# Start-up schedule of the first input block: gating of the early loads on the SP queue and filler matmuls on TensorE

A Trainium2 kernel in raw Bass, reviewed for correctness before it was run.

## The reference

~~~python
import numpy as np
import jax
import jax.numpy as jnp
def _softmax(x, axis=-1):
    return jax.nn.softmax(x, axis=axis)
def _gelu(x):
    return jax.nn.gelu(x, approximate=True)
def _silu(x):
    return jax.nn.silu(x)
def _sigmoid(x):
    return jax.nn.sigmoid(x)
def _layernorm(x, axis=-1, eps=1e-05):
    m = jnp.mean(x, axis=axis, keepdims=True)
    v = jnp.var(x, axis=axis, keepdims=True)
    return (x - m) / jnp.sqrt(v + eps)
def _scatter_add(tgt, idx, src, axis=0):
    return tgt.at[idx].add(src)
def _segment_sum(src, seg, n):
    return jax.ops.segment_sum(src, seg, n)
kernel_name = 'mk_cond_resid_d1_seqx_r4_2056f0'
def setup_inputs(seed: int=0):
    np.random.seed(seed)
    _w = jnp.asarray
    def _rec_inputs():
        import jax
        import jax.numpy as jnp
        _rk = jax.random.key(seed)
        x = -0.000125 + 0.9999 * jax.random.normal(jax.random.fold_in(_rk, 1), (32, 256, 256), jnp.float32)
        _lenS = 256 - jax.random.randint(jax.random.fold_in(_rk, 7), (32,), 0, max(1, 256 // 4) + 1, jnp.int32)
        _lenS2 = 256 - jax.random.randint(jax.random.fold_in(_rk, 8), (32,), 0, max(1, 256 // 4) + 1, jnp.int32)
        itok_B_0_15 = jax.random.randint(jax.random.fold_in(_rk, 11), (32,), 0, 16, jnp.int32)
        return (x, itok_B_0_15)
    x, itok_B_0_15 = _rec_inputs()
    def _L0_cond_setup():
        import jax, jax.numpy as jnp
        import numpy as np
        B, N, DIM = (32, 256, 256)
        HID = 1024
        PART = 64
        OUT = 256
        SHARED = OUT - PART
        E = 16
        key = jax.random.key(seed)
        ks = jax.random.split(key, 8)
        s = 0.02
        return {'x': jax.random.normal(ks[0], (B, N, DIM), dtype=jnp.float32), 'indices': jax.random.randint(ks[1], (B,), 0, E, dtype=jnp.int64), 'fc1_w': jax.random.normal(ks[2], (HID, DIM), dtype=jnp.float32) * s, 'fc1_b': jnp.zeros((HID,), dtype=jnp.float32), 'fc2_w': jax.random.normal(ks[3], (SHARED, HID), dtype=jnp.float32) * s, 'fc2_b': jnp.zeros((SHARED,), dtype=jnp.float32), 'experts_w': jax.random.normal(ks[4], (E, PART, HID), dtype=jnp.float32) * s, 'experts_b': jnp.zeros((E, PART), dtype=jnp.float32)}
    _L0_cond_all = _L0_cond_setup()
    _L0_cond_in = {k: v for k, v in _L0_cond_all.items() if k in ('fc1_w', 'fc1_b', 'fc2_w', 'fc2_b', 'experts_w', 'experts_b')}
    del _L0_cond_all
    return {'x': x, 'itok_B_0_15': itok_B_0_15, 'L0_cond_fc1_w': _L0_cond_in['fc1_w'], 'L0_cond_fc1_b': _L0_cond_in['fc1_b'], 'L0_cond_fc2_w': _L0_cond_in['fc2_w'], 'L0_cond_fc2_b': _L0_cond_in['fc2_b'], 'L0_cond_experts_w': _L0_cond_in['experts_w'], 'L0_cond_experts_b': _L0_cond_in['experts_b']}
def reference(x, itok_B_0_15, L0_cond_fc1_w, L0_cond_fc1_b, L0_cond_fc2_w, L0_cond_fc2_b, L0_cond_experts_w, L0_cond_experts_b):
    import jax
    import jax.numpy as jnp
    def _L0_cond_ref(x, indices, fc1_w, fc1_b, fc2_w, fc2_b, experts_w, experts_b):
        import jax, jax.numpy as jnp
        import numpy as np
        B, N, DIM = (32, 256, 256)
        HID = 1024
        PART = 64
        OUT = 256
        SHARED = OUT - PART
        E = 16
        h = jax.nn.gelu(jnp.einsum('bnd,hd->bnh', x, fc1_w) + fc1_b, approximate=False)
        shared = jnp.einsum('bnh,sh->bns', h, fc2_w) + fc2_b
        We = experts_w[indices]
        be = experts_b[indices]
        expert_x = jnp.einsum('bnh,bph->bnp', h, We) + be[:, None, :]
        return jnp.concatenate([shared, expert_x], axis=-1)
    x = x + _L0_cond_ref(x, itok_B_0_15, L0_cond_fc1_w, L0_cond_fc1_b, L0_cond_fc2_w, L0_cond_fc2_b, L0_cond_experts_w, L0_cond_experts_b)
    return x
_drawn_inputs = setup_inputs
def setup_inputs(seed=0):
    import zlib
    import numpy as np
    out = dict(_drawn_inputs(seed))
    spreads = {'L0_cond_fc1_b': (0.0, 0.1), 'L0_cond_fc2_b': (0.0, 0.1), 'L0_cond_experts_b': (0.0, 0.1)}
    factors = {}
    for name, (base, spread) in spreads.items():
        noise = np.random.default_rng([zlib.crc32(name.encode()), seed]).standard_normal(out[name].shape)
        drawn = base * np.exp(spread * noise) if base else spread * noise
        out[name] = jnp.asarray(drawn.astype(out[name].dtype))
    for name, factor in factors.items():
        out[name] = (out[name] * factor).astype(out[name].dtype)
    return out
~~~

## The kernel before

This version passed the check below.

Parts that the change does not touch are left out, as marked.

~~~python
from contextlib import ExitStack
import concourse.bass as bass
from concourse import mybir
FP32 = mybir.dt.float32
FP32R = mybir.dt.float32r
BF16 = mybir.dt.bfloat16
ALU = mybir.AluOpType
ACT = mybir.ActivationFunctionType
HI, LO = 0, 1
A, B = 0, 1
def cond_mlp_residual(nc, x, index, fc1_w, fc1_b, fc2_w, fc2_b, experts_w, experts_b, out):
    P = 128
    ROWS, SEQ, DIM = x.shape
    HID = fc1_w.shape[0]
    SHARED = fc2_w.shape[0]
    E, PART = experts_w.shape[0], experts_w.shape[1]
    OUT = SHARED + PART
    R = 2
    T = SEQ // P
    TILES = R * T
    TOK = TILES * P
    BLOCKS = ROWS // R
    D = DIM // P
    K = HID // P
    HALF = K // 2
    GROUPS = 2
    PLAIN = 2
    PAIRS = K // 2
    BANK = 512
    GELUS = 4
    SLOTS = 6
    WARM = 12
    W_A11, W_A12, W_A22, W_S1, W_S2, W_S3, W_S4, W_A21 = range(8)
    X_B11, X_B21, X_B22, X_T1, X_T2, X_T3, X_T4 = range(7)
    S_ORDER = (0, 1, 3, 2)
    BANK_A, BANK_B, BANK_C = (0, 1), 2, 3
    S = 32
    Q = P // S
    XJ = DIM // Q
    HJ = HID // Q
    PA = PART // S
    SA = SHARED // S
    M = TOK // S
    x_blocks = x.rearrange("(n b) (t p) d -> n p (b t) d", b=R, p=P)
    out_blocks = out.rearrange("(n b) (t p) d -> n p (b t) d", b=R, p=P)
    x_pieces = x.rearrange("(n b) (m r) (q j) -> n q r (b m) j", b=R, r=S, q=Q)
    w1_halves = fc1_w.rearrange("(q h p) d -> h p q d", q=Q, p=P)
    w1_pieces = fc1_w.rearrange("(m r) (q j) -> q r m j", r=S, q=Q)
    w2_v = fc2_w.rearrange("(a r) (q j) -> q r a j", r=S, q=Q)
    ctx = ExitStack()
    with ctx:
        def sbuf(name, shape, dtype=FP32):
            return ctx.enter_context(nc.sbuf_tensor(name, shape, dtype))
        def psum(name, shape):
            return ctx.enter_context(nc.psum_tensor(name, shape, FP32))
        def sem(name):
            return ctx.enter_context(nc.semaphore(name))
        w1t = sbuf("w1t", [P, 8, 2, HALF * P], FP32R)
        w2t = sbuf("w2t", [P, 2, K, PART + SHARED + PART], FP32R)
        xt = sbuf("xt", [P, 2, 7, 2, SEQ], FP32R)
        ht = sbuf("ht", [P, SLOTS, 2, 2, TOK], FP32R)
        gelu = sbuf("gelu", [P, GELUS, 2, TOK])
        work = sbuf("work", [P, 4096])
        b_rows = sbuf("b_rows", [P, BANK])
        w1_in = sbuf("w1_in", [P, K, DIM])
        w2_piece = sbuf("w2_piece", [P, SA, HJ])
        resid = sbuf("resid", [P, 2, TILES, DIM])
        pieces = sbuf("pieces", [P, 4, M * XJ])
        bias = sbuf("bias", [P, SHARED])
        e_bias = sbuf("e_bias", [P, 2, R, PART])
        ident = sbuf("ident", [P, P])
        warm_in = sbuf("warm_in", [P, P])
        b1_in = sbuf("b1_in", [K, P])
        b1 = sbuf("b1", [P, K])
        index_sb = sbuf("index_sb", [1, ROWS], mybir.dt.int32)
        upper = work[:, 0:1024].rearrange("p (j t) -> p j t", j=2)
        s1 = work[:, 1024:1536].rearrange("p (j t) -> p j t", j=2)
        s5 = work[:, 1536:2048].rearrange("p (j t) -> p j t", j=2)
        c22 = work[:, 2048:2560].rearrange("p (j t) -> p j t", j=2)
        v_sum = work[:, 2560:3072].rearrange("p (j t) -> p j t", j=2)
        t_sum = work[:, 3072:4096].rearrange("p (o t) -> p o t", o=4)
        w1_piece = work[:, 0:2048].rearrange("p (q k j) -> p q k j", q=Q, k=K)
        s_in = w1_in.rearrange("p k d -> p (k d)").rearrange("p (s q i c) -> p s q i c", s=4, q=Q, c=S)
        x_slot, e_slot = (2, 0), (1, 3)
        fc1_ps = psum("fc1_ps", [P, 4, BANK])
        acc_ps = psum("acc_ps", [P, 2, BANK])
        tr_ps = psum("tr_ps", [P, 2, BANK])
        xt_plain = [xt[:, n, 0:4, :, :].rearrange("p (d v) h t -> p d v (h t)", d=D)
                    for n in range(PLAIN)]
        xt0 = xt_plain[0]
        x0_loaded = [sem(f"x0_loaded{b}") for b in range(R)]
        x_loaded = [sem(f"x_loaded{n}") for n in range(2)]
        xp_loaded = [sem(f"xp_loaded{n}") for n in range(2)]
        e_loaded = [sem(f"e_loaded{n}") for n in range(2)]
        be_loaded = [sem(f"be_loaded{n}") for n in range(2)]
        stored = [sem(f"stored{n}") for n in range(2)]
        w1_loaded = [sem(f"w1_loaded{n}") for n in range(2)]
        w1p_loaded = sem("w1p_loaded")
        w2_loaded = sem("w2_loaded")
        b1_loaded = sem("b1_loaded")
        b2_loaded = sem("b2_loaded")
        index_loaded = sem("index_loaded")
        ident_zeroed = sem("ident_zeroed")
        ident_ready = sem("ident_ready")
        gelu_loaded = sem("gelu_loaded")
        x0_tr = sem("x0_tr")
        w1_tr = sem("w1_tr")
        b1_tr = sem("b1_tr")
        conv_filled = sem("conv_filled")
        p1_filled = sem("p1_filled")
        p2_filled = sem("p2_filled")
        p5_filled = sem("p5_filled")
        p6_filled = sem("p6_filled")
        p3_filled = sem("p3_filled")
        p7_filled = sem("p7_filled")
        p4_filled = sem("p4_filled")
        fc2_done = sem("fc2_done")
        tile_filled = sem("tile_filled")
        x0_hi = sem("x0_hi")
        x1_hi = sem("x1_hi")
        w1_hi = sem("w1_hi")
        s_hi = sem("s_hi")
        w2_hi = sem("w2_hi")
        e_hi = sem("e_hi")
        xb_hi = sem("xb_hi")
        xt_hi = sem("xt_hi")
        conv_gelu = sem("conv_gelu")
        s1_copied = sem("s1_copied")
        s5_copied = sem("s5_copied")
        b_copied = sem("b_copied")
        up_gelu = sem("up_gelu")
        c21_gelu = sem("c21_gelu")
        c22_gelu = sem("c22_gelu")
        h_hi = sem("h_hi")
        warm_ready = sem("warm_ready")
        b1_ready = sem("b1_ready")
        x0_lo = sem("x0_lo")
        x1_lo = sem("x1_lo")
        w1_lo = sem("w1_lo")
        s_sq = sem("s_sq")
        s_lo = sem("s_lo")
        plain_lo = sem("plain_lo")
        w2_sq = sem("w2_sq")
        w2_lo = sem("w2_lo")
        e_sq = sem("e_sq")
        e_lo = sem("e_lo")
        x_sq = sem("x_sq")
        t_added = sem("t_added")
        xb_lo = sem("xb_lo")
        c11_added = sem("c11_added")
        v_added = sem("v_added")
        c12_added = sem("c12_added")
        c22_added = sem("c22_added")
        drained = sem("drained")
        s_added = sem("s_added")
        h_lo = sem("h_lo")
        xt_lo = sem("xt_lo")
        resid_ready = sem("resid_ready")
        def group(n, g):
            return GROUPS * (n - PLAIN) + g
        def pair_at(t, half):
            return PAIRS * PLAIN + 2 * t + half
        def wait_h_lo(engine, q):
            if PAIRS <= q < PAIRS + 2:
                engine.wait_ge(plain_lo, q - PAIRS + 1)
            else:
                engine.wait_ge(h_lo, q + 1 if q < PAIRS else q - 1)
        def chunk_of(q, j):
            return 2 * (q % PAIRS) + j
        def s_bank(s):
            return (S_ORDER.index(s) + 1) % 2
        def additions(b):
            return 2 - b
        def drained_at(n, b, t):
            if n == 0:
                return 2 + b
            per_tile = 1 if n == LAST and b == 1 else 2 * additions(b)
            return 3 + 12 * (n - 1) + 8 * b + per_tile * (t + 1)
        def fc2_end(n, b, r):
            if n == 0:
                return r + 1
            late = (2 if b == 0 else -1) if n == LAST and r >= 2 else 0
            return PAIRS + R * PAIRS * (n - 1) + PAIRS * b + r + late + 1
        def tile_at(n, b):
            return 1 if n == 0 else R * (n - 1) + b + 2
        def acc_bank(n, b, t):
            return fc1_ps[:, BANK_B + t, :] if n == LAST and b == 0 else acc_ps[:, t, :]
        def fc2_columns(b):
            return slice(b * PART, b * PART + OUT)
        def expert_columns(v, b):
            return w2t[:, v, :, b * OUT:b * OUT + PART]
        def both_columns(v, half):
            return w2t[:, v, half * HALF:(half + 1) * HALF, :]\
                .rearrange("p k (s c) -> p s k c", c=PART)[:, 0:1 + OUT // PART:OUT // PART]
        def both_rows(half):
            return tr_ps[:, half, :].rearrange("p (k b c) -> p b k c", k=HALF, b=R)
        LAST = BLOCKS - 1
        LAST_T = group(LAST, GROUPS - 1)
        def feature_chunk(rows, d):
            return rows.rearrange("p (c d) -> p d c", d=D)[:, d, :]
        def bank(i):
            return fc1_ps[:, i, :].rearrange("p (j t) -> p j t", j=2)
        def load_w1(queue, half):
            queue.dma_start(w1_in[:, half * HALF:(half + 1) * HALF, :], w1_halves[half])\
                .then_inc(w1_loaded[half], 16)
        def w1_ps(half, d):
            return acc_ps[:, d, :] if half == 0 else fc1_ps[:, 2 + d, :]
        def x0_row(v, b):
            return xt0[:, :, v, b * SEQ:(b + 1) * SEQ]
        def x0_bank(b):
            return tr_ps[:, b, :].rearrange("p (d t) -> p d t", d=D)
        block = ctx.enter_context(nc.Block())
        @block.sync
        def _(sp):
            def load_experts(n):
                par = n % 2
                numbers = [sp.value_load(index_sb[0:1, R * n + b:R * n + b + 1],
                                         min_val=0, max_val=E - 1) for b in range(R)]
                dst = pieces[:, e_slot[par], :].rearrange("p (a j) -> p a j", j=HJ)
                for b, e in enumerate(numbers):
                    rows = experts_w[bass.ds(e, 1), :, :].rearrange(
                        "o (a r) (q j) -> q r (o a) j", r=S, q=Q)
                    for q in range(Q):
                        sp.dma_start(dst[S * q:S * (q + 1), PA * b:PA * (b + 1), :], rows[q])\
                            .then_inc(e_loaded[par], 16)
                return numbers
            def load_expert_bias(n, numbers):
                par = n % 2
                for b, e in enumerate(numbers):
                    sp.dma_start(e_bias[:, par, b, :],
                                 experts_b[bass.ds(e, 1), :].to_broadcast([P, PART]))\
                        .then_inc(be_loaded[par], 16)
            def load_x(n):
                sp.dma_start(resid[:, n % 2, :, :], x_blocks[n]).then_inc(x_loaded[n % 2], 16)
            def load_x_pieces(n):
                dst = pieces[:, x_slot[n % 2], :].rearrange("p (m j) -> p m j", m=M)
                for q in range(Q):
                    sp.dma_start(dst[S * q:S * (q + 1), :, :], x_pieces[n][q])\
                        .then_inc(xp_loaded[n % 2], 16)
            def store(n, b):
                sp.wait_ge(drained, drained_at(n, b, T - 1))
                ts = slice(b * T, (b + 1) * T)
                sp.dma_start(out_blocks[n][:, ts, :], resid[:, n % 2, ts, :])\
                    .then_inc(stored[n % 2], 16)
            def load_w1_pieces():
                for q in range(Q):
                    sp.dma_start(w1_piece[S * q:S * (q + 1), :, :, :]
                                 .rearrange("p q k j -> p (q k) j"), w1_pieces[q])\
                        .then_inc(w1p_loaded, 16)
            def load_x0(b):
                ts = slice(b * T, (b + 1) * T)
                sp.dma_start(resid[:, 0, ts, :], x_blocks[0][:, ts, :]).then_inc(x0_loaded[b], 16)
            load_x0(0)
            sp.wait_ge(x0_loaded[0], 16)
            load_x0(1)
            load_w1(sp, 1)
            for q in range(Q):
                sp.dma_start(w2_piece[S * q:S * (q + 1), :, :], w2_v[q]).then_inc(w2_loaded, 16)
            sp.wait_ge(index_loaded, 16)
            numbers = load_experts(0)
            load_x_pieces(1)
            load_expert_bias(0, numbers)
            load_x_pieces(2)
            numbers = load_experts(1)
            load_w1_pieces()
            sp.dma_start(bias[:, :], fc2_b.rearrange("(o n) -> o n", o=1).to_broadcast([P, SHARED]))\
                .then_inc(b2_loaded, 16)
            load_expert_bias(1, numbers)
            load_x(1)
            sp.wait_ge(x_sq, D)
            load_x_pieces(3)
            sp.wait_ge(e_sq, R)
            numbers = load_experts(2)
            sp.wait_ge(x_sq, 2 * D)
            load_x_pieces(4)
            sp.wait_ge(resid_ready, 4)
            load_expert_bias(2, numbers)
            store(0, 0)
            for n in range(PLAIN, BLOCKS):
                if n + 3 <= LAST:
                    sp.wait_ge(x_sq, D * (n + 1))
                    load_x_pieces(n + 3)
                store(n - 2, 1)
                sp.wait_ge(stored[n % 2], 16 * R * (n // 2))
                load_x(n)
                if n + 1 <= LAST:
                    sp.wait_ge(e_sq, R * n)
                    numbers = load_experts(n + 1)
                    sp.wait_ge(resid_ready, 4 * n)
                    load_expert_bias(n + 1, numbers)
                store(n - 1, 0)
            store(LAST - 1, 1)
            store(LAST, 0)
            for t in range(T):
                sp.wait_ge(drained, drained_at(LAST, 1, t))
                sp.dma_start(out_blocks[LAST][:, T + t, :], resid[:, LAST % 2, T + t, :])\
                    .then_inc(stored[LAST % 2], 16)
            for par in range(2):
                sp.wait_ge(stored[par], 16 * (R * (BLOCKS // 2) + (par == LAST % 2)))
        @block.gpsimd
        def _(pool):
            def residual(n, b):
                par = n % 2
                if n == 0:
                    pool.wait_ge(x0_loaded[b], 16)
                    pool.wait_ge(x0_tr, R)
                else:
                    pool.wait_ge(x_loaded[par], 16 * ((n + 1) // 2))
                pool.wait_ge(b2_loaded, 16)
                pool.wait_ge(be_loaded[par], 16 * R * (n // 2 + 1))
                rows = resid[:, par, b * T:(b + 1) * T, :]
                nc.gpsimd.tensor_tensor(
                    rows[:, :, 0:SHARED], rows[:, :, 0:SHARED],
                    bias[:, :].unsqueeze(1).to_broadcast([P, T, SHARED]),
                    ALU.add).then_inc(resid_ready, 1)
                nc.gpsimd.tensor_tensor(
                    rows[:, :, SHARED:OUT], rows[:, :, SHARED:OUT],
                    e_bias[:, par, b, :].unsqueeze(1).to_broadcast([P, T, PART]),
                    ALU.add).then_inc(resid_ready, 1)
            def pair_lo(q):
                slot = q % SLOTS
                pool.wait_ge(h_hi, q + 1)
                nc.gpsimd.tensor_tensor(
                    ht[:, slot, LO, :, :].rearrange("p k t -> p (k t)"),
                    gelu[:, q % GELUS, :, :].rearrange("p k t -> p (k t)"),
                    ht[:, slot, HI, :, :].rearrange("p k t -> p (k t)").bitcast(FP32),
                    ALU.subtract).then_inc(h_lo, 1)
            def x_sums_lo(n):
                pool.wait_ge(xt_hi, n - 1)
                nc.gpsimd.tensor_tensor(
                    xt[:, n % 2, X_T1:X_T4 + 1, LO, :], t_sum,
                    xt[:, n % 2, X_T1:X_T4 + 1, HI, :].bitcast(FP32),
                    ALU.subtract).then_inc(xt_lo, 1)
            def weight_rows(part, d):
                rows = w1_piece.rearrange("p q (h l i) (c d) -> p l d (q h) i c", h=2, l=2, d=D)
                return rows[:, part, d]
            def made(s):
                return s_in[:, s].rearrange("p q (h i) c -> p (q h) i c", h=2)
            def weight_sum(s, in0, in1, op):
                nc.gpsimd.tensor_tensor(made(s), in0, in1, op).then_inc(s_added, 1)
            nc.gpsimd.memset(ident[:, :], 0.0).then_inc(ident_zeroed, 1)
            pool.wait_ge(ident_zeroed, 1)
            nc.gpsimd.affine_select(out=ident[:, :], in_=ident[:, :], compare_op=ALU.not_equal,
                                    fill=1.0, base=0, pattern=[[-1, P]], channel_multiplier=1)\
                .then_inc(ident_ready, 1)
            for r in range(PAIRS):
                pair_lo(r)
            x_sums_lo(PLAIN)
            pool.wait_ge(w1p_loaded, 16 * Q)
            pool.wait_ge(w1_tr, 2 * D)
            weight_sum(0, weight_rows(1, 0), weight_rows(1, 1), ALU.add)
            pool.wait_ge(s_added, 1)
            weight_sum(1, made(0), weight_rows(0, 0), ALU.subtract)
            pool.wait_ge(s_added, 2)
            weight_sum(3, weight_rows(0, 1), made(1), ALU.subtract)
            weight_sum(2, weight_rows(0, 0), weight_rows(1, 0), ALU.subtract)
            for b in range(R):
                residual(0, b)
            for r in range(2, PAIRS):
                pair_lo(PAIRS + r)
            for b in range(R):
                residual(1, b)
            for n in range(PLAIN, BLOCKS):
                for g in range(GROUPS):
                    t = group(n, g)
                    if t > 0:
                        pair_lo(pair_at(t - 1, 0))
                        pair_lo(pair_at(t - 1, 1))
                    if g == 0 and n + 1 <= LAST:
                        x_sums_lo(n + 1)
                    if g == 1:
                        for b in range(R):
                            residual(n, b)
            pair_lo(pair_at(LAST_T, 0))
            pair_lo(pair_at(LAST_T, 1))
        @block.scalar
        def _(act):
            def x0_high(b):
                act.wait_ge(x0_tr, b + 1)
                nc.scalar.activation(x0_row(HI, b), x0_bank(b), ACT.Copy).then_inc(x0_hi, 1)
            def w1_slots(half, d, v):
                cols = slice(2 * half * P, (2 * half + 2) * P)
                if d == 0:
                    return w1t[:, W_A11:W_A21 + 1:W_A21 - W_A11, v, cols]
                return w1t[:, W_A12:W_A22 + 1, v, cols]
            def w1_high(half, d):
                act.wait_ge(w1_tr, D * half + d + 1)
                src = w1_ps(half, d).rearrange("p (l c) -> p l c", l=2)
                nc.scalar.activation(w1_slots(half, d, HI), src, ACT.Copy).then_inc(w1_hi, 1)
# ... lines 390 to 878 left out
                add_c22(t)
            drain(LAST - 1, 1)
            experts_square(LAST, 1)
            experts_low(LAST, 1)
            drain(LAST, 0)
            drain_last()
        @block.tensor
        def _(pe):
            def transposes(dst, tiles):
                for c, tile in enumerate(tiles):
                    last = nc.tensor.transpose(dst[:, c * P:(c + 1) * P], tile, ident[:, :])
                return last
            def warm(times):
                bits = warm_in[:, :].bitcast(BF16)
                for _ in range(times):
                    nc.tensor.matmul(fc1_ps[:, 2, 0:2 * P], bits[:, 0:P], bits,
                                     start=True, stop=True)
            def x0_banks(b):
                pe.wait_ge(x0_loaded[b], 16)
                transposes(tr_ps[:, b, :], [feature_chunk(resid[:, 0, b * T + t, :], d)
                                            for d in range(D) for t in range(T)]).then_inc(x0_tr, 1)
            def w1_bank(half, d):
                dst = w1_ps(half, d).rearrange("p (k q c) -> p q k c", q=Q, c=S)
                for q in range(Q):
                    last = nc.tensor.transpose(
                        dst[:, q], feature_chunk(w1_in[:, half * HALF + q, :], d), ident[:, :])
                return last
            def conv_operand(j, d, v):
                m = 2 * (j // 4) + j % 2
                slot = ((W_A11, W_A12), (W_A21, W_A22))[j // 2 % 2][d]
                return w1t[:, slot, v, m * P:(m + 1) * P]
            def conv_chunk(c):
                k = chunk_of(c // 2, c % 2)
                if 2 <= c < 4:
                    pe.wait_ge(w1_lo, c + 1)
                if c >= 4:
                    pe.wait_ge(conv_gelu, c - 3)
                terms = [(d, w, v) for d in range(D) for w, v in ((HI, HI), (HI, LO), (LO, HI))]
                for at, (d, w, v) in enumerate(terms):
                    last = nc.tensor.matmul(fc1_ps[:, c % 4, :], conv_operand(k, d, w),
                                            xt_plain[c // K][:, d, v, :],
                                            start=(at == 0), stop=(at == len(terms) - 1))
                last.then_inc(conv_filled, 1)
            def first(c, b, d, w, v):
                return nc.tensor.matmul(fc1_ps[:, c, b * SEQ:(b + 1) * SEQ], conv_operand(c, d, w),
                                        xt0[:, d, v, b * SEQ:(b + 1) * SEQ],
                                        start=(b == 0 and d == 0 and w == v), stop=True,
                                        skip_group_check=True)
            def product(n, g, dst, w, o, fresh):
                for j in range(2):
                    ms = slice((2 * g + j) * P, (2 * g + j + 1) * P)
                    for at, (wv, xv) in enumerate(((HI, HI), (HI, LO), (LO, HI))):
                        last = nc.tensor.matmul(
                            fc1_ps[:, dst, j * SEQ:(j + 1) * SEQ], w1t[:, w, wv, ms],
                            xt[:, n % 2, o, xv, :], start=(fresh and j == 0 and at == 0),
                            stop=True, skip_group_check=True)
                return last
            def product4(t):
                n, g = t // 2 + PLAIN, t % 2
                pe.wait_ge(c22_added, t + 1)
                product(n, g, BANK_A[t % 2], W_A22, X_T4, False).then_inc(p4_filled, 1)
            def fc2_first(r, first, count):
                for u in range(first, first + count):
                    t, j = u // 2, u % 2
                    b = t // T
                    k = chunk_of(r, j)
                    if u == 0:
                        wait_h_lo(pe, r)
                        if r % 2 == 0:
                            pe.wait_ge(e_lo, r // 2 + 1)
                        if r == 0:
                            pe.wait_ge(w2_lo, 4)
                    ts = slice(t * P, (t + 1) * P)
                    dst = acc_ps[:, b, (t % T) * OUT:(t % T + 1) * OUT]
                    for at, (v, w) in enumerate(((HI, HI), (HI, LO), (LO, HI))):
                        last = nc.tensor.matmul(
                            dst, ht[:, r, v, j, ts], w2t[:, w, k, fc2_columns(b)],
                            start=(r == 0 and u % (2 * T) == 0 and at == 0), stop=True,
                            skip_group_check=True)
                    if u == 7:
                        last.then_inc(fc2_done, 1)
                    elif r == PAIRS - 1 and u == 3:
                        last.then_inc(tile_filled, 1)
            def fc2(n, b, r):
                q = PAIRS * n + r
                wait_h_lo(pe, q)
                if n == 1 and b == 0 and r % 2 == 0:
                    pe.wait_ge(e_lo, 3 + r // 2)
                elif n > 1 and r == 0:
                    pe.wait_ge(e_lo, R * n + b + 1)
                for u in range(2 * T):
                    j, t = u // T, u % T
                    k = chunk_of(q, j)
                    if r == 0 and j == 0 and not (n == LAST and b == 0):
                        if b == 1 and n == LAST:
                            pe.wait_ge(drained, drained_at(n - 1, 1, t))
                        elif n == 1 and b == 0:
                            pe.wait_ge(drained, drained_at(0, t, 0))
                        else:
                            pe.wait_ge(drained, drained_at(n - (1 - b), 1 - b, t))
                    ts = slice((b * T + t) * P, (b * T + t + 1) * P)
                    acc = acc_bank(n, b, t)
                    nc.tensor.matmul(acc.rearrange("p (v o) -> p v o", v=2),
                                     ht[:, q % SLOTS, HI, j, ts], w2t[:, :, k, fc2_columns(b)],
                                     start=(k == 0), stop=True, skip_group_check=True)
                    last = nc.tensor.matmul(acc[:, OUT:2 * OUT],
                                            ht[:, q % SLOTS, LO, j, ts],
                                            w2t[:, HI, k, fc2_columns(b)],
                                            start=False, stop=True, skip_group_check=True)
                    if u == 3:
                        last.then_inc(fc2_done, 1)
                    elif r == PAIRS - 1 and u == 2:
                        last.then_inc(tile_filled, 1)
            def fc2_last(t, r):
                q = PAIRS * LAST + r
                wait_h_lo(pe, q)
                if r == 0:
                    pe.wait_ge(e_lo, R * LAST + 2)
                    pe.wait_ge(drained, drained_at(LAST - 1, 1, t))
                ts = slice((T + t) * P, (T + t + 1) * P)
                for j in range(2):
                    k = chunk_of(q, j)
                    for v, w in ((HI, HI), (HI, LO), (LO, HI)):
                        last = nc.tensor.matmul(acc_ps[:, t, 0:OUT], ht[:, q % SLOTS, v, j, ts],
                                                w2t[:, w, k, fc2_columns(1)],
                                                start=(k == 0 and v == HI and w == HI), stop=True,
                                                skip_group_check=True)
                if t == T - 1 and r != 2:
                    last.then_inc(fc2_done, 1)
                elif r == PAIRS - 1:
                    last.then_inc(tile_filled, 1)
            pe.wait_ge(warm_ready, 1)
            warm(WARM)
            pe.wait_ge(ident_ready, 1)
            x0_banks(0)
            pe.wait_ge(w1_loaded[0], 16)
            for d in range(D):
                w1_bank(0, d).then_inc(w1_tr, 1)
            x0_banks(1)
            pe.wait_ge(b1_loaded, 16)
            nc.tensor.transpose(fc1_ps[:, 3, 0:K], b1_in[:, :], ident[0:K, 0:K]).then_inc(b1_tr, 1)
            pe.wait_ge(x0_hi, 1)
            for d in range(D):
                pe.wait_ge(w1_hi, d + 1)
                for c in range(2):
                    first(c, 0, d, HI, HI)
                pe.wait_ge(x0_lo, 1)
                for c in range(2):
                    first(c, 0, d, HI, LO)
            for d in range(D):
                pe.wait_ge(w1_lo, d + 1)
                for c in range(2):
                    first(c, 0, d, LO, HI)
            pe.wait_ge(w1_loaded[1], 16)
            pe.wait_ge(b1_ready, 1)
            for d in range(D):
                w1_bank(1, d).then_inc(w1_tr, 1)
            pe.wait_ge(x0_hi, 2)
            for c in range(2):
                for w, v in ((HI, HI), (LO, HI), (HI, LO)):
                    if v == LO:
                        pe.wait_ge(x0_lo, 2)
                    for d in range(D):
                        last = first(c, 1, d, w, v)
                last.then_inc(conv_filled, 1)
            conv_chunk(2)
            conv_chunk(3)
            pe.wait_ge(w1_lo, 4)
            conv_chunk(4)
            conv_chunk(5)
            conv_chunk(6)
            conv_chunk(7)
            fc2_first(0, 0, 8)
            pe.wait_ge(x1_lo, D)
            conv_chunk(K)
            for at in range(6):
                fc2_first(1 + at // 2, at % 2 * 4, 4)
                conv_chunk(K + 1 + at)
            conv_chunk(2 * K - 1)
            for n in range(PLAIN, BLOCKS):
                for g in range(GROUPS):
                    t = group(n, g)
                    a = BANK_A[t % 2]
                    if t > 0:
                        product4(t - 1)
                    if g == 0:
                        pe.wait_ge(xb_lo, 2 * (n - 1))
                    if t >= 2:
                        pe.wait_ge(c21_gelu, 2 * (t - 1))
                    else:
                        pe.wait_ge(conv_gelu, PLAIN * K - 3 + t)
                    product(n, g, a, W_A11, X_B11, True).then_inc(p1_filled, 1)
                    if t == 0:
                        fc2(n - 1, g, 0)
                    if t > 0:
                        pe.wait_ge(c12_added, t)
                    else:
                        pe.wait_ge(conv_gelu, PLAIN * K)
                    product(n, g, BANK_C, W_A12, X_B21, True).then_inc(p2_filled, 1)
                    if g == 0:
                        pe.wait_ge(xt_lo, n - 1)
                    if t > 0:
                        pe.wait_ge(s5_copied, t)
                    else:
                        pe.wait_ge(s_lo, 1)
                    product(n, g, BANK_B, W_S1, X_T1, True).then_inc(p5_filled, 1)
                    if t > 0:
                        fc2(n - 1, g, 0)
                    pe.wait_ge(s1_copied, t + 1)
                    if t == 0:
                        pe.wait_ge(s_lo, 2)
                    product(n, g, a, W_S2, X_T2, False).then_inc(p6_filled, 1)
                    fc2(n - 1, g, 1)
                    pe.wait_ge(c11_added, t + 1)
                    if t == 0:
                        pe.wait_ge(s_lo, 3)
                    product(n, g, BANK_C, W_S4, X_B22, True).then_inc(p3_filled, 1)
                    fc2(n - 1, g, 2)
                    pe.wait_ge(v_added, t + 1)
                    if t == 0:
                        pe.wait_ge(s_lo, 4)
                    product(n, g, a, W_S3, X_T3, False).then_inc(p7_filled, 1)
                    fc2(n - 1, g, 3)
            product4(LAST_T)
            pe.wait_ge(s5_copied, LAST_T + 1)
            pe.wait_ge(c12_added, LAST_T + 1)
            fc2(LAST, 0, 0)
            fc2(LAST, 0, 1)
            for r in range(2):
                for t in range(T):
                    fc2_last(t, r)
            fc2(LAST, 0, 2)
            fc2(LAST, 0, 3)
            for t in range(T):
                for r in range(2, PAIRS):
                    fc2_last(t, r)
_INS = ["x", "itok_B_0_15", "L0_cond_fc1_w", "L0_cond_fc1_b", "L0_cond_fc2_w", "L0_cond_fc2_b",
        "L0_cond_experts_w", "L0_cond_experts_b"]
def kernel(**inputs):
    import numpy as np
    import concourse.bacc as bacc
    from concourse.bass_utils import run_bass_kernel_spmd
    nc = bacc.Bacc("TRN2", target_bir_lowering=False, num_devices=1)
    arrays, args = {}, []
    for name in _INS:
        a = np.ascontiguousarray(inputs[name])
        arrays[f"in_{name}"] = a
        args.append(nc.dram_tensor(f"in_{name}", a.shape, mybir.dt.from_np(a.dtype),
                                   kind="ExternalInput").ap())
    out = nc.dram_tensor("out", arrays["in_x"].shape, FP32, kind="ExternalOutput").ap()
    cond_mlp_residual(nc, *args, out)
    r = run_bass_kernel_spmd(nc, [arrays], core_ids=[0])
    return r.results[0]["out"]
~~~

## The change

The change tightens the start of the kernel. The second half of x block 0 is queued once the first half has begun to complete, rather than after it has fully landed, so that the two transfers overlap while the first keeps its head start. TensorE runs `FILL` extra dummy matmuls after the first x transposes, so the array stays active while it waits for the first half of fc1's weights. No arithmetic result is meant to change.

~~~diff
--- before.py
+++ after.py
@@ -28,9 +28,9 @@
     PAIRS = K // 2
     BANK = 512
     GELUS = 4
     SLOTS = 6
-    WARM = 12
+    WARM, FILL = 12, 4
     W_A11, W_A12, W_A22, W_S1, W_S2, W_S3, W_S4, W_A21 = range(8)
     X_B11, X_B21, X_B22, X_T1, X_T2, X_T3, X_T4 = range(7)
     S_ORDER = (0, 1, 3, 2)
     BANK_A, BANK_B, BANK_C = (0, 1), 2, 3
@@ -250,9 +250,9 @@
             def load_x0(b):
                 ts = slice(b * T, (b + 1) * T)
                 sp.dma_start(resid[:, 0, ts, :], x_blocks[0][:, ts, :]).then_inc(x0_loaded[b], 16)
             load_x0(0)
-            sp.wait_ge(x0_loaded[0], 16)
+            sp.wait_ge(x0_loaded[0], 2)
             load_x0(1)
             load_w1(sp, 1)
             for q in range(Q):
                 sp.dma_start(w2_piece[S * q:S * (q + 1), :, :], w2_v[q]).then_inc(w2_loaded, 16)
@@ -1010,8 +1010,9 @@
             pe.wait_ge(warm_ready, 1)
             warm(WARM)
             pe.wait_ge(ident_ready, 1)
             x0_banks(0)
+            warm(FILL)
             pe.wait_ge(w1_loaded[0], 16)
             for d in range(D):
                 w1_bank(0, d).then_inc(w1_tr, 1)
             x0_banks(1)
~~~

## The check

The check is the build for the chip, then a run in the instruction-level simulator with its race detector on. The run must end, and the outputs must be finite and agree with the reference within bounds. The ways it can end:

A. it passes
B. a data race: two accesses to the same memory (SBUF, PSUM or DRAM) that nothing orders, a PSUM bank conflict among them
C. a semaphore race: a wait that different increments can meet, or an increment or clear that is not ordered with a wait and can change what the wait sees
D. deadlock or hang: instructions wait on each other for ever, whether the build finds the cycle, the simulator stops, or the run times out
E. NaN or inf turns up in an output or on the way
F. wrong values: finite, but they differ from the reference by more than the check allows
G. a read of memory that was never written or still holds another tile's data, or an access out of bounds
H. the build refuses the kernel: no space, an operand or instruction that the hardware rules do not allow, or a check of the builder such as low-precision accumulation
I. the chip stops the program with an error

## The review, before the run

**The lowered wait.** `sp.wait_ge(x0_loaded[0], 2)` deserves the least trust. The only increment of this semaphore is the +16 of `load_x0(0)`; `load_x0(1)` uses `x0_loaded[1]`. The Trainium skill's DMA page says up to 16 engines post completion separately, and an intermediate value does not tell which bytes have landed. A wait at 2 therefore proves nothing about the data. The question is whether anything relied on SP having seen 16.

- `load_x0(1)` writes `resid[:, 0, 2:4, :]`, while the first load writes `resid[:, 0, 0:2, :]`. The two are disjoint and read disjoint DRAM rows.
- The next SP DMAs write `w1_in`, `w2_piece`, `pieces` and later `w1_piece`, `bias`, `e_bias` and `resid[:, 1]`. None of these is the first load's destination.
- PE reads the first half after its own `pe.wait_ge(x0_loaded[b], 16)`.
- GpSimd adds the residual after its own `pool.wait_ge(x0_loaded[b], 16)`, and `pool.wait_ge(x0_tr, R)` orders that in-place write after PE's reads.
- `store(0, 0)` waits on `drained`. GpSimd's residual additions, signalled through `resid_ready`, carry the full load wait. The drain code itself is in the part left out, and the change does not touch it.
- `load_x(2)` overwrites `resid[:, 0]` only after `stored[0]` reaches 16 * 2 * 1 = 32.

Every visible data reader keeps a full wait, so SP's gate is only pacing.

**Semaphore race.** One DMA feeds the semaphore, so no other instruction's increment can satisfy the wait. If completion is modelled as one +16, threshold 2 is met by that event alone. If it is modelled as sixteen +1 increments, any two can meet it, and a strict checker could object. No page says the simulator rejects this, but the doubt stays open.

**Deadlock.** 16 is at least 2, so the wait always ends. SP proceeds no later than before. `warm` contains no wait.

**Filler matmuls and PSUM.** `warm` writes `fc1_ps[:, 2, 0:2 * P]`, which is 256 fp32 columns inside one 512-column bank. Neighbouring activity uses other banks:

- `x0_banks(0)` writes `tr_ps[:, 0]`, and ScalarE may be reading it during the filler.
- `w1_bank(0, d)` writes `acc_ps[:, d]`.
- The b1 transpose uses `fc1_ps[:, 3]`.
- The first products use `fc1_ps` banks 0 and 1.

The three PSUM tensors occupy 4 + 2 + 2 = 8 banks, with no overlap. Bank 2's next use is `w1_bank(1, 0)`, later in PE program order. Its visible ScalarE reader waits through `w1_tr` for the later transpose, so it cannot meet the filler.

**Accumulation bits.** The filler uses `start=True, stop=True`, and no group is open in bank 2. The Trainium skill's PSUM page limits the clearing to that bank and the written quadrants. `conv_chunk(2)` later starts its own group there, and banks 0 and 1 are unaffected.

**warm_in.** `pe.wait_ge(warm_ready, 1)` precedes both calls. The bf16 view is [128, 256]; a 128-column stationary operand and 256 moving columns give a [128, 256] output. These are the same operands the earlier version used twelve times. The extra reads run after `x0_tr` reaches 1, so a hidden writer of `warm_in` ordered only by `x0_tr` would now race. The buffer's name and visible uses give no sign of one.

**PE semaphores.** `x0_tr` is attached to the last transpose of `x0_banks(0)`, before the filler. Filler matmuls increment nothing, so the counts of `x0_tr`, `w1_tr` and `conv_filled` are unchanged. Four more matmuls are a delay only.

**Values and builder.** No result path, shape, dtype or allocation changes. Filler output is overwritten by transposes covering bank 2 before it is used. A builder rule against DMA waits that are not multiples of 16 would refuse the kernel, but the skill presents multiples of 16 as guidance for authors and shows no such builder check.

Chances: A 67%, B 5%, C 18%, D 2%, E 1%, F 2%, G 1%, H 3%, I 1%.

Forecast: A.

## The result

The version failed with a semaphore race.

~~~text
SemaphoreRace: SP (I-54) waits for semaphore $100 x0_loaded0 >= 2, which can be met part-way through SP (I-52) (incremented it to 16): on hardware the wait may pass before all of it has landed.
~~~

## The repair

A later version passed the same check. Against the failing version:

~~~diff
--- before.py
+++ after.py
@@ -127,18 +127,19 @@
         conv_gelu = sem("conv_gelu")
         s1_copied = sem("s1_copied")
         s5_copied = sem("s5_copied")
         b_copied = sem("b_copied")
         up_gelu = sem("up_gelu")
         c21_gelu = sem("c21_gelu")
         c22_gelu = sem("c22_gelu")
         h_hi = sem("h_hi")
         warm_ready = sem("warm_ready")
+        warmed = sem("warmed")
         b1_ready = sem("b1_ready")
         x0_lo = sem("x0_lo")
         x1_lo = sem("x1_lo")
         w1_lo = sem("w1_lo")
         s_sq = sem("s_sq")
         s_lo = sem("s_lo")
         plain_lo = sem("plain_lo")
         w2_sq = sem("w2_sq")
         w2_lo = sem("w2_lo")
@@ -245,19 +246,19 @@
             def load_w1_pieces():
                 for q in range(Q):
                     sp.dma_start(w1_piece[S * q:S * (q + 1), :, :, :]
                                  .rearrange("p q k j -> p (q k) j"), w1_pieces[q])\
                         .then_inc(w1p_loaded, 16)
             def load_x0(b):
                 ts = slice(b * T, (b + 1) * T)
                 sp.dma_start(resid[:, 0, ts, :], x_blocks[0][:, ts, :]).then_inc(x0_loaded[b], 16)
             load_x0(0)
-            sp.wait_ge(x0_loaded[0], 2)
+            sp.wait_ge(warmed, 1)
             load_x0(1)
             load_w1(sp, 1)
             for q in range(Q):
                 sp.dma_start(w2_piece[S * q:S * (q + 1), :, :], w2_v[q]).then_inc(w2_loaded, 16)
             sp.wait_ge(index_loaded, 16)
             numbers = load_experts(0)
             load_x_pieces(1)
             load_expert_bias(0, numbers)
             load_x_pieces(2)
@@ -885,20 +886,21 @@
         @block.tensor
         def _(pe):
             def transposes(dst, tiles):
                 for c, tile in enumerate(tiles):
                     last = nc.tensor.transpose(dst[:, c * P:(c + 1) * P], tile, ident[:, :])
                 return last
             def warm(times):
                 bits = warm_in[:, :].bitcast(BF16)
                 for _ in range(times):
-                    nc.tensor.matmul(fc1_ps[:, 2, 0:2 * P], bits[:, 0:P], bits,
-                                     start=True, stop=True)
+                    last = nc.tensor.matmul(fc1_ps[:, 2, 0:2 * P], bits[:, 0:P], bits,
+                                            start=True, stop=True)
+                return last
             def x0_banks(b):
                 pe.wait_ge(x0_loaded[b], 16)
                 transposes(tr_ps[:, b, :], [feature_chunk(resid[:, 0, b * T + t, :], d)
                                             for d in range(D) for t in range(T)]).then_inc(x0_tr, 1)
             def w1_bank(half, d):
                 dst = w1_ps(half, d).rearrange("p (k q c) -> p q k c", q=Q, c=S)
                 for q in range(Q):
                     last = nc.tensor.transpose(
                         dst[:, q], feature_chunk(w1_in[:, half * HALF + q, :], d), ident[:, :])
@@ -1002,19 +1004,20 @@
                         last = nc.tensor.matmul(acc_ps[:, t, 0:OUT], ht[:, q % SLOTS, v, j, ts],
                                                 w2t[:, w, k, fc2_columns(1)],
                                                 start=(k == 0 and v == HI and w == HI), stop=True,
                                                 skip_group_check=True)
                 if t == T - 1 and r != 2:
                     last.then_inc(fc2_done, 1)
                 elif r == PAIRS - 1:
                     last.then_inc(tile_filled, 1)
             pe.wait_ge(warm_ready, 1)
-            warm(WARM)
+            warm(WARM - 3).then_inc(warmed, 1)
+            warm(3)
             pe.wait_ge(ident_ready, 1)
             x0_banks(0)
             warm(FILL)
             pe.wait_ge(w1_loaded[0], 16)
             for d in range(D):
                 w1_bank(0, d).then_inc(w1_tr, 1)
             x0_banks(1)
             pe.wait_ge(b1_loaded, 16)
             nc.tensor.transpose(fc1_ps[:, 3, 0:K], b1_in[:, :], ident[0:K, 0:K]).then_inc(b1_tr, 1)
~~~

## Which parts matter

Each of these was run through the same check:

- only the part of the repair at lines 136 to 136 (from `b1_ready = sem("b1_ready")`) of the failing version: failed with a semaphore race, as before
- only the part of the repair at lines 894 to 895 (from `nc.tensor.matmul(fc1_ps[:, 2, 0:2 * P], bits[:, 0:P], bits,`) of the failing version: failed with a semaphore race, as before
- the repair without its part at lines 254 to 254 (from `sp.wait_ge(x0_loaded[0], 2)`) of the failing version: failed with a semaphore race, as before
- the repair without its part at lines 1011 to 1011 (from `warm(WARM)`) of the failing version: deadlocked ("DeadlockException: Deadlock detected! / simulate(): machine quiescent with 27 timeline(s) still parked — deadlock: /   core 0 I-1360: parked on SemWait { wait: SyncWait { sync_type: semaphore, id: 150, ant_name: Some("h_hi"), wait_mode: sem_ge_imm, wait_value: Some(1), wait_reg: None }, receive_overhead_ns: 35 }")

## Why

**The fault.** The failing version changed one threshold on the SP queue. `load_x0(0)` ends in `.then_inc(x0_loaded[b], 16)` with b = 0, and no other printed line raises `x0_loaded[0]`. The next SP line became `sp.wait_ge(x0_loaded[0], 2)`.

The semaphore goes from 0 to 16 through one DMA. The Trainium skill's DMA page says those 16 are not a single step. Up to 16 engines each post +1 when their own share has landed, and only the full 16 means that all data has landed.

A threshold of 2 lies strictly between 0 and 16, so it can be met while the DMA is still in flight. Which engines' increments meet it is not fixed either. The tool says this: SP (I-54) waits for `x0_loaded0 >= 2`, "which can be met part-way through SP (I-52) (incremented it to 16)". I-52 is `load_x0(0)`, the only source of that increment in the printed code, and I-54 is the lowered wait.

The message names no damaged data. The second load writes `resid[:, 0, 2:4, :]` and the first writes `resid[:, 0, 0:2, :]`. PE and GpSimd each wait for `x0_loaded[b]` at 16 before they touch a half. What was rejected is the wait itself.

**What the repair does.** It replaces the wait by `sp.wait_ge(warmed, 1)`. The semaphore `warmed` is raised once, by 1, from a TensorE matmul: `warm(WARM - 3).then_inc(warmed, 1)`, the ninth of the twelve warm-up matmuls. An increment of 1 from one instruction has no part-way value. SP still holds back the second load for a while, but the delay now comes from PE progress, not from a partial DMA count.

**What the runs decide.**
- The repair without its part at line 254 fails with the same race. Within this repair, replacing that wait is therefore necessary to remove the fault.
- The new semaphore alone, and the changed `warm` alone, leave the race in place. They only supply what the new wait needs.
- The repair without its part at line 1011 deadlocks. In code order SP issues `load_x0(0)`, then stops at `sp.wait_ge(warmed, 1)`, and `load_x0(1)` comes after that. Nothing raises `warmed` any more, so the second load is never issued. PE later waits in `x0_banks(1)` for `x0_loaded[1]` at 16, and its later work never runs. The quoted wait for `h_hi` at 1 matches GpSimd's first `pair_lo(0)` and is a consequence further down. That run shows a flaw of the half repair, not of the failing version.

The `return last` in `warm` is needed because `.then_inc` is called on its result. The repair without that part was not run.

`warm(FILL)` and `FILL = 4` stay in the passing version, and the message names an SP wait, so nothing shown ties the filler matmuls to the failure.

**Cure or silence.** The repair cures it: no printed SP wait depends on a partial DMA count now, and the printed waits on `x0_loaded` that guard data keep 16. Putting 16 back in the wait while keeping `warm(FILL)` would be a smaller repair (not run). The earlier version, with 16 and no filler, passed.

**What is not settled.** The repaired version passed with no printed SP wait on `x0_loaded[0]` at all, which suggests that no part left out relied on SP having seen the whole first load; the left-out code itself is not shown. No run shows wrong data from the lowered wait.

## On a chip

By the same page, on a chip the wait could pass with part of the first load still in flight. In the printed code the later SP DMAs that touch those bytes, first `store(0, 0)` and then `load_x(2)`, come after waits on `drained` and `stored`, and the printed readers on PE and GpSimd wait for 16, so the effect to expect is an earlier or less predictable start of the second load. No chip run is shown.

## The review in hindsight

The review found the place and the mechanism but chose A. It named the lowered wait as deserving the least trust, and said that an intermediate value proves nothing about the data. Under "Semaphore race" it wrote "If it is modelled as sixteen +1 increments, any two can meet it, and a strict checker could object."

The next sentence, "No page says the simulator rejects this, but the doubt stays open.", is true of the pages; what went wrong is the weight, 18% for C against 67% for A. The review also rested on the finding that every visible data reader keeps a full wait. That finding holds for the printed code, but it answers a data race and not a semaphore race.

Case C asks whether different increments can meet a wait, and the review's own words had just said yes for the model of sixteen +1 increments. The line before the change used 16, and 2 falls inside one DMA's rise from 0 to 16. The alternative model, one atomic +16, contradicted the page the review had cited a few lines earlier.

The checks of the filler matmuls, their PSUM bank and the PE counts were right: `warm(FILL)` survives in the passing version.

## What to carry to other kernels

When a change lowers a wait on a DMA semaphore, compare the threshold with the full increments of the DMAs that raise it. A value strictly inside one DMA's +16 can be met part-way, and the check rejected that here even though the printed readers of the data on PE and GpSimd wait for the full count. If the wait is only for pacing, a semaphore that one compute instruction raises by 1 is one replacement. Check first that nothing behind the wait relied on it for the data, and that the increment is really in the program: the repair without it deadlocked.
